# A change to a kernel

A Trainium2 kernel in Tile. Each change is traced through the code before it is run; then its result is given, and at the end why.

## The inputs

From the reference program:

~~~python
kernel_name = 'mk_perceiver_d1_seqx_r4_b6d09a'
~~~

The reference program's inputs, by name, type and shape:

~~~text
x: float32 [1, 128, 512]
ctx_2048: float32 [1, 12544, 512]
L0_xattn_Wq: float32 [512, 2048]
L0_xattn_Wk: float32 [512, 2048]
L0_xattn_Wv: float32 [512, 2048]
L0_xattn_Wo: float32 [2048, 512]
L0_attn_log_decay: float32 [16]
L0_attn_Wq: float32 [512, 512]
L0_attn_Wk: float32 [512, 512]
L0_attn_Wv: float32 [512, 512]
L0_attn_Wo: float32 [512, 512]
L0_attn_Wg1: float32 [512, 32]
L0_attn_Wg2: float32 [32, 512]
L0_attn_norm_w: float32 [512]
L0_ffn_w1: float32 [2048, 512]
L0_ffn_b1: float32 [2048]
L0_ffn_ln_g: float32 [2048]
L0_ffn_ln_b: float32 [2048]
L0_ffn_w2: float32 [512, 2048]
L0_ffn_b2: float32 [512]
~~~

## The kernel

This version passes the check below.

~~~python
from contextlib import ExitStack
import concourse.bass as bass
import concourse.tile as tile
from concourse import bass_isa, mybir
from concourse.masks import make_identity
from concourse._compat import with_exitstack
F32 = mybir.dt.float32
F32R = mybir.dt.float32r
BF16 = mybir.dt.bfloat16
I32 = mybir.dt.int32
AF = mybir.ActivationFunctionType
ALU = mybir.AluOpType
AX = mybir.AxisListType
P = 128
D = 512
NC = D // P
H = 16
HD = 128
LHD = D // H
G = 4
NG = H // G
S = 12544
NP = S // (2 * P)
FF = 2048
NF = FF // P
EPS = 1e-5
MAGIC = 12582912.0
@with_exitstack
def tile_perceiver_layer(
    ctx: ExitStack,
    tc: tile.TileContext,
    x: bass.AP,
    c: bass.AP,
    cT: bass.AP,
    x_wq: bass.AP,
    x_wkT: bass.AP,
    x_wv: bass.AP,
    x_wo: bass.AP,
    log_decay: bass.AP,
    a_wq: bass.AP,
    a_wk: bass.AP,
    a_wv: bass.AP,
    a_wo: bass.AP,
    a_wg1: bass.AP,
    a_wg2: bass.AP,
    a_norm_w: bass.AP,
    w1T: bass.AP,
    b1: bass.AP,
    ln_g: bass.AP,
    ln_b: bass.AP,
    w2T: bass.AP,
    b2: bass.AP,
    out: bass.AP,
):
    nc = tc.nc
    PSUM = bass.MemoryType.PSUM
    const = ctx.enter_context(tc.tile_pool(name="const", bufs=1))
    small = ctx.enter_context(tc.tile_pool(name="small", bufs=8))
    dram = ctx.enter_context(tc.tile_pool(name="dram", bufs=1, space=bass.MemoryType.DRAM))
    x0 = const.tile([P, D], F32, name="x0")
    nc.sync.dma_start(out=x0, in_=x)
    x1 = const.tile([P, D], F32, name="x1")
    ident = const.tile([P, P], F32, name="ident")
    make_identity(nc, ident)
    def col(name):
        return small.tile([P, 1], F32, tag="col_" + name, name=name)
    def row_rsqrt(src, mult=1.0):
        t = small.tile(list(src.shape), F32, tag="rsq", name="rsq")
        nc.vector.tensor_scalar(t, src, mult, EPS, ALU.mult, ALU.add)
        nc.scalar.activation(t, t, AF.Sqrt)
        r = small.tile(list(src.shape), F32, tag="rsr", name="rsr")
        nc.vector.reciprocal(r, t)
        return r
    def layernorm(dst, src, width):
        n = width // 512
        st = small.tile([P, n, 6], F32, tag="bn", name="bn")
        for i in range(n):
            nc.vector.bn_stats(out=st[:, i, :], in_=src[:, i * 512 : (i + 1) * 512])
        mv = small.tile([P, 2], F32, tag="mv", name="mv")
        nc.vector.bn_aggr(out=mv, in_=st)
        r = row_rsqrt(mv[:, 1:2])
        nc.vector.tensor_scalar(dst, src, mv[:, 0:1], r, ALU.subtract, ALU.mult)
    sc_d = [[dram.tile([P, 2, 1024], F32, name=f"sc{i}_{f}") for f in range(2)] for i in range(NP)]
    S1, S2, S3, S4, A11, A12, A22, A21 = range(8)
    B11, B21, B22, T1, T2, T3, T4 = range(7)
    att = ExitStack()
    ctp = att.enter_context(tc.tile_pool(name="ct", bufs=2))
    kqx = ExitStack()
    kqp = kqx.enter_context(tc.tile_pool(name="kq", bufs=1, side="right"))
    kqh = [[kqp.tile([P, 2, 512], F32R, name=f"kqh{f}_{s}") for s in range(7)] for f in range(2)]
    kql = [[kqp.tile([P, 2, 512], F32R, name=f"kql{f}_{s}") for s in range(7)] for f in range(2)]
    def load_ct(i):
        raw = ctp.tile([P, 8, 2, P], F32, tag="raw", name="ctr", bufs=1)
        nc.sync.dma_start(out=raw[:, A11:, :, :], in_=cT[i])
        return raw
    def split_ct(raw):
        r = lambda s: raw[:, s, :, :]
        nc.vector.tensor_tensor(r(S1), r(A21), r(A22), ALU.add)
        nc.vector.tensor_tensor(r(S3), r(A11), r(A21), ALU.subtract)
        nc.vector.tensor_tensor(r(S2), r(S1), r(A11), ALU.subtract)
        nc.vector.tensor_tensor(r(S4), r(A12), r(S2), ALU.subtract)
        hi = ctp.tile([P, 7, 2, P], F32R, tag="hi", name="cth")
        lo = ctp.tile([P, 7, 2, P], F32R, tag="lo", name="ctl")
        nc.scalar.copy(hi, raw[:, :7, :, :])
        nc.vector.tensor_tensor(lo, raw[:, :7, :, :], hi, ALU.subtract)
        return hi, lo
    with tc.tile_pool(name="pro", bufs=3) as pro, tc.tile_pool(name="pro1", bufs=1) as pro1, tc.tile_pool(
        name="ps_pro", bufs=2, space=PSUM
    ) as ps_pro:
        def load_w(h2):
            hs = slice(h2 * 256, (h2 + 1) * 256)
            wq = pro.tile([P, NC, 256], F32, tag="wq", name="wq")
            nc.sync.dma_start(out=wq, in_=x_wq[:, hs].rearrange("(c p) e -> p c e", p=P))
            wk = pro.tile([P, 2, D], F32, tag="wk", name="wk")
            nc.sync.dma_start(out=wk, in_=x_wkT[hs, :].rearrange("(h p) d -> p h d", p=P))
            return wq, wk
        ws = [load_w(h2) for h2 in range(3)]
        raw0 = load_ct(0)
        xn = pro.tile([P, D], F32, tag="qT", name="xn", bufs=2)
        layernorm(xn, x0, D)
        xnT = pro1.tile([P, NC, P], F32, name="xnT")
        pt = ps_pro.tile([P, NC, P], F32, tag="q", name="pt")
        for i in range(NC):
            nc.tensor.transpose(pt[:, i, :], xn[:, i * P : (i + 1) * P], ident)
        nc.vector.tensor_copy(xnT, pt)
        def project_q(wq):
            pq = ps_pro.tile([P, 2, P], F32, tag="q", name="pq")
            for j in range(2):
                for cc in range(NC):
                    nc.tensor.matmul(
                        pq[:, j, :],
                        lhsT=wq[:, cc, j * HD : (j + 1) * HD],
                        rhs=xnT[:, cc, :],
                        start=(cc == 0),
                        stop=(cc == NC - 1),
                    )
            qT = pro.tile([P, 2, P], F32, tag="qT", name="qT", bufs=2)
            nc.scalar.mul(qT, pq, HD**-0.5)
            return qT
        def project_k(h2, wk, qT, rawb):
            pk = ps_pro.tile([P, 2, 2, 256], F32, tag="k", name="pk")
            for cc in range(NC):
                for j in range(2):
                    nc.tensor.matmul(
                        pk[:, cc // 2, cc % 2, j * P : (j + 1) * P],
                        lhsT=wk[:, j, cc * P : (cc + 1) * P],
                        rhs=qT[:, j, :],
                        start=True,
                        stop=True,
                    )
            g, o = h2 // 2 % 2, h2 % 2 * 256
            nc.scalar.copy(rawb[:, :, g, :, o : o + 256], pk)
        def operands(f, rawb):
            b11, b12, b21, b22 = (rawb[:, a, b, :, :] for a in range(2) for b in range(2))
            def put(s, v):
                hi, lo = kqh[f][s], kql[f][s]
                nc.scalar.copy(hi, v)
                nc.vector.tensor_tensor(lo, v, hi, ALU.subtract)
            put(B11, b11)
            t1 = ctp.tile([P, 2, 512], F32, tag="hi", name="t1")
            nc.vector.tensor_tensor(t1, b12, b11, ALU.subtract)
            t2 = ctp.tile([P, 2, 512], F32, tag="lo", name="t2")
            nc.vector.tensor_tensor(t2, b22, t1, ALU.subtract)
            put(T2, t2)
            nc.vector.tensor_tensor(t2, b21, t2, ALU.subtract)
            put(T1, t1)
            nc.vector.tensor_tensor(t1, b22, b12, ALU.subtract)
            put(T3, t1)
            put(B21, b21)
            put(T4, t2)
            put(B22, b22)
        qT = project_q(ws[0][0])
        for h2 in range(8):
            if h2 + 3 < 8:
                ws.append(load_w(h2 + 3))
            nxt = project_q(ws[h2 + 1][0]) if h2 + 1 < 8 else None
            if h2 % 4 == 0:
                rawb = pro1.tile([P, 2, 2, 2, 512], F32, tag="rawb", name="rawb")
            project_k(h2, ws[h2][1], qT, rawb)
            qT = nxt
            if h2 % 4 == 3:
                operands(h2 // 4, rawb)
            if h2 == 3:
                cur = split_ct(raw0)
    mbp = att.enter_context(tc.tile_pool(name="mb", bufs=1))
    mb = [mbp.tile([P, 1024], F32, name=f"mb{f}") for f in range(2)]
    iop = att.enter_context(tc.tile_pool(name="io", bufs=3))
    p1 = ExitStack()
    mxp = p1.enter_context(tc.tile_pool(name="mx", bufs=1))
    mx = [mxp.tile([P, 1024], F32, name=f"mx{f}") for f in range(2)]
    tmp = p1.enter_context(tc.tile_pool(name="tmp", bufs=1))
    psx = ExitStack()
    ps_s = psx.enter_context(tc.tile_pool(name="ps_s", bufs=8, space=PSUM))
    def scores(i, f, hi, lo):
        def product(ps, a, b, first):
            n = 0
            for cc in range(2):
                for lt, rt in ((lo, kqh), (hi, kql), (hi, kqh)):
                    nc.tensor.matmul(
                        ps, lhsT=lt[:, a, cc, :], rhs=rt[f][b][:, cc, :], start=(first and n == 0), stop=(n == 5),
                        skip_group_check=True,
                    )
                    n += 1
            return ps
        def bank():
            return ps_s.tile([P, 512], F32, tag="s", name="ps")
        so = iop.tile([P, 2, 1024], F32, tag="io", name="so")
        c11, c12, c21, c22 = (so[:, j, b * 512 : (b + 1) * 512] for j in range(2) for b in range(2))
        p1s = tmp.tile([P, 512], F32, tag="p1", name="p1s")
        u2 = tmp.tile([P, 512], F32, tag="u2", name="u2")
        u3 = tmp.tile([P, 512], F32, tag="u3", name="u3")
        p1 = product(bank(), A11, B11, True)
        nc.scalar.copy(p1s, p1)
        p6 = product(bank(), S2, T2, True)
        nc.vector.tensor_tensor(u2, p6, p1s, ALU.add)
        p7 = product(bank(), S3, T3, True)
        nc.vector.tensor_tensor(u3, p7, u2, ALU.add)
        p5 = product(bank(), S1, T1, True)
        nc.vector.tensor_tensor(c22, p5, u3, ALU.add)
        p4 = product(bank(), A22, T4, True)
        nc.vector.tensor_tensor(c21, p4, u3, ALU.add)
        product(p1, A12, B21, False)
        nc.scalar.copy(c11, p1)
        product(p5, S4, B22, False)
        def finish():
            nc.vector.tensor_tensor(c12, p5, u2, ALU.add)
            if i == 0:
                nc.vector.tensor_tensor(mx[f], so[:, 0, :], so[:, 1, :], ALU.max)
            else:
                for j in range(2):
                    nc.vector.tensor_tensor(mx[f], mx[f], so[:, j, :], ALU.max)
            nc.sync.dma_start(out=sc_d[i][f], in_=so)
        return finish
    units = [(i, f) for i in range(NP - 2) for f in range(2)]
    units += [(i, f) for f in range(2) for i in (NP - 2, NP - 1)]
    cts = {0: cur}
    last = None
    for i, f in units:
        if i + 1 not in cts and i + 1 < NP:
            raw = load_ct(i + 1)
        last = scores(i, f, *cts[i])
        if (i, f) != units[-1]:
            last()
        if i + 1 not in cts and i + 1 < NP and (f == 1 or i == NP - 2):
            cts[i + 1] = split_ct(raw)
        if (i, f) == (NP - 1, 0):
            nc.gpsimd.partition_all_reduce(mb[0], mx[0], P, bass_isa.ReduceOp.max)
    kqx.close()
    prx = ExitStack()
    prp = prx.enter_context(tc.tile_pool(name="pr", bufs=2, side="right", reuse_waits="tile"))
    def load_pair(i, f):
        si = iop.tile([P, 2, 1024], F32, tag="io", name="si")
        nc.sync.dma_start(out=si, in_=sc_d[i][f])
        raw = ctp.tile([P, 2, D], F32, tag="raw", name="cr", bufs=1)
        nc.sync.dma_start(out=raw, in_=c[i])
        hi = ctp.tile([P, 2, D], F32R, tag="hi", name="ch")
        lo = ctp.tile([P, 2, D], F32R, tag="lo", name="cl")
        return si, hi, lo, raw
    def split_pair(si, hi, lo, raw):
        nc.scalar.copy(hi, raw)
        nc.vector.tensor_tensor(lo, raw, hi, ALU.subtract)
    def soften(si, j, f):
        s = si[:, j, :]
        nc.vector.tensor_tensor(s, s, mb[f], ALU.subtract)
        nc.scalar.activation(s, s, AF.Exp)
        ph = prp.tile([P, 1024], F32R, tag="ph", name="ph")
        nc.scalar.copy(ph, s)
        return s, ph
    def split(pr, ph):
        pl = prp.tile([P, 1024], F32R, tag="pl", name="pl")
        nc.vector.tensor_tensor(pl, pr, ph, ALU.subtract)
        return pl
    def weigh(pu, j, ch, cl, ph, pl, first, last):
        for b in range(2):
            for cc in range(NC):
                cs = slice(cc * P, (cc + 1) * P)
                bs = slice(b * 512, (b + 1) * 512)
                for n, (lt, rt) in enumerate(((cl, ph), (ch, pl), (ch, ph))):
                    nc.tensor.matmul(
                        pu[b][cc], lhsT=lt[:, j, cs], rhs=rt[:, bs], start=(first and n == 0), stop=(last and n == 2)
                    )
    steps = [(f, i, j) for f in range(2) for i in range(NP) for j in range(2)]
    pairs, soft = {}, {}
    def prefetch(k):
        if k < len(steps):
            f, i, j = steps[k]
            if j == 0:
                pairs[f, i] = load_pair(i, f)
    def start(k):
        if k < len(steps):
            f, i, j = steps[k]
            if j == 0:
                split_pair(*pairs[f, i])
            soft[k] = soften(pairs[f, i][0], j, f)
    prefetch(0)
    start(0)
    last()
    psx.close()
    nc.gpsimd.partition_all_reduce(mb[1], mx[1], P, bass_isa.ReduceOp.max)
    p1.close()
    keep = ExitStack()
    keepp = keep.enter_context(tc.tile_pool(name="keep", bufs=1))
    uT = [keepp.tile([P, NC, 1024], F32, name=f"uT{f}") for f in range(2)]
    lsum = [keepp.tile([P, 1024], F32, name=f"lsum{f}") for f in range(2)]
    rl = [keepp.tile([P, 1024], F32, name=f"rl{f}") for f in range(2)]
    with tc.tile_pool(name="ps_u", bufs=1, space=PSUM, reuse_waits="tile") as ps_u:
        prefetch(2)
        for k, (f, i, j) in enumerate(steps):
            first, last = i == 0 and j == 0, i == NP - 1 and j == 1
            pr, ph = soft.pop(k)
            pl = split(pr, ph)
            start(k + 1)
            prefetch(k + 3)
            if first:
                pu = [[ps_u.tile([P, 512], F32, name=f"pu{b}_{cc}") for cc in range(NC)] for b in range(2)]
                nc.vector.tensor_copy(lsum[f], pr)
            else:
                nc.vector.tensor_tensor(lsum[f], lsum[f], pr, ALU.add)
            weigh(pu, j, pairs[f, i][1], pairs[f, i][2], ph, pl, first, last)
            if last:
                for b in range(2):
                    for cc in range(NC):
                        dst = uT[f][:, cc, b * 512 : (b + 1) * 512]
                        if cc % 2 == 0:
                            nc.vector.tensor_copy(dst, pu[b][cc])
                        else:
                            nc.scalar.copy(dst, pu[b][cc])
                nc.gpsimd.partition_all_reduce(rl[f], lsum[f], P, bass_isa.ReduceOp.add)
            if i == 2 and j == 0 and f == 1:
                nc.vector.reciprocal(rl[0], rl[0])
    nc.vector.reciprocal(rl[1], rl[1])
    prx.close()
    wpool = ctx.enter_context(tc.tile_pool(name="w", bufs=4, side="right"))
    ps_s = ctx.enter_context(tc.tile_pool(name="ps_o", bufs=1, space=PSUM))
    ps_t = ctx.enter_context(tc.tile_pool(name="ps_t", bufs=2, space=PSUM))
    ps_v = ctx.enter_context(tc.tile_pool(name="ps_v", bufs=2, space=PSUM))
    ps_m = ctx.enter_context(tc.tile_pool(name="ps_m", bufs=2, space=PSUM))
    def by_cols(w, g):
        t = wpool.tile([P, NC, 512], F32, tag="w", name="w")
        nc.sync.dma_start(out=t, in_=w[:, g * 512 : (g + 1) * 512].rearrange("(c p) e -> p c e", p=P))
        return t
    def by_rows(w, g):
        t = wpool.tile([P, 4, D], F32, tag="w", name="w")
        nc.sync.dma_start(out=t, in_=w[g * 512 : (g + 1) * 512, :].rearrange("(h p) d -> p h d", p=P))
        return t
    def transpose_into(dst, src, n):
        for i0 in range(0, n, 4):
            k = min(4, n - i0)
            pt = ps_t.tile([P, 4, P], F32, tag="t", name="pt")
            for i in range(k):
                nc.tensor.transpose(pt[:, i, :], src[:, (i0 + i) * P : (i0 + i + 1) * P], ident)
            if (i0 // 4) % 2 == 0:
                nc.vector.tensor_copy(dst[:, i0 : i0 + k, :], pt[:, :k, :])
            else:
                nc.scalar.copy(dst[:, i0 : i0 + k, :], pt[:, :k, :])
    po = ps_s.tile([P, 2, 512], F32, tag="s", name="po")
    with tc.tile_pool(name="heads", bufs=2) as heads:
        cTs = {}
        def values(g):
            f, b = g // 2, g % 2
            wv = by_cols(x_wv, g)
            pc = ps_m.tile([P, G, P], F32, tag="m", name="pc")
            for j in range(G):
                for cc in range(NC):
                    nc.tensor.matmul(
                        pc[:, j, :],
                        lhsT=wv[:, cc, j * HD : (j + 1) * HD],
                        rhs=uT[f][:, cc, b * 512 + j * P : b * 512 + (j + 1) * P],
                        start=(cc == 0),
                        stop=(cc == NC - 1),
                    )
            cTs[g] = heads.tile([P, G, P], F32, tag="cT", name="cTg")
            nc.vector.tensor_tensor(
                cTs[g].rearrange("p a b -> p (a b)"), pc.rearrange("p a b -> p (a b)"),
                rl[f][:, b * 512 : (b + 1) * 512], ALU.mult,
            )
        def outs(g):
            wo = by_rows(x_wo, g)
            for j in range(G):
                h = g * G + j
                nc.tensor.matmul(po[:, 0, :], lhsT=cTs[g][:, j, :], rhs=wo[:, j, :], start=(h == 0), stop=(h == H - 1))
        for g in range(NG + 1):
            if g < NG:
                values(g)
            if g > 0:
                outs(g - 1)
    nc.vector.tensor_tensor(x1, po[:, 0, :], x0, ALU.add)
    keep.close()
    att.close()
    post = ctx.enter_context(tc.tile_pool(name="post", bufs=1))
    a_w = [by_rows(w, 0) for w in (a_wq, a_wk, a_wv, a_wo)]
    wg1 = post.tile([P, NC, P], F32, name="wg1")
    nc.gpsimd.memset(wg1, 0.0)
    nc.sync.dma_start(out=wg1[:, :, :LHD], in_=a_wg1.rearrange("(c p) k -> p c k", p=P))
    wg2 = post.tile([P, D], F32, name="wg2")
    nc.gpsimd.memset(wg2, 0.0)
    nc.sync.dma_start(out=wg2[:LHD, :], in_=a_wg2)
    ld = post.tile([P, H], F32, name="ld")
    nc.sync.dma_start(out=ld, in_=log_decay.partition_broadcast(P))
    w1 = [post.tile([P, FF], F32, name=f"w1_{i}") for i in range(NC)]
    for i in range(NC):
        nc.sync.dma_start(out=w1[i], in_=w1T[i * P : (i + 1) * P, :])
    w2 = [post.tile([P, 4, D], F32, name=f"w2_{i}") for i in range(4)]
    for i in range(4):
        nc.sync.dma_start(out=w2[i], in_=w2T[i * 512 : (i + 1) * 512, :].rearrange("(f p) d -> p f d", p=P))
    rows = {}
    rpool = ctx.enter_context(tc.tile_pool(name="rows", bufs=1))
    for name, ap, n in (("nw", a_norm_w, D), ("b2", b2, D), ("b1", b1, FF), ("lg", ln_g, FF), ("lb", ln_b, FF)):
        rows[name] = rpool.tile([P, n], F32, name="row_" + name)
        nc.sync.dma_start(out=rows[name], in_=ap.partition_broadcast(P))
    di = post.tile([P, P], I32, name="di")
    nc.gpsimd.iota(di, pattern=[[1, P]], base=0, channel_multiplier=-1)
    df = post.tile([P, P], F32, name="df")
    nc.vector.tensor_copy(df, di)
    nc.vector.tensor_scalar_max(df, df, 0.0)
    decay = post.tile([P, H, P], F32, tag="decay_h", name="decay")
    for h in range(H):
        nc.scalar.activation(decay[:, h, :], df, AF.Exp, scale=ld[:, h : h + 1])
    nc.gpsimd.affine_select(
        out=decay, in_=decay, pattern=[[0, H], [1, P]], compare_op=ALU.is_ge, fill=0.0, base=0, channel_multiplier=-1
    )
    work = ctx.enter_context(tc.tile_pool(name="work", bufs=1, side="right"))
    ones = post.tile([P, P], F32, name="ones")
    nc.gpsimd.memset(ones, 1.0)
    def weight_quant(tiles, engine, name):
        parts = post.tile([P, 2, 2], F32, name=name + "_parts")
        for i, t in enumerate(tiles):
            nc.vector.tensor_reduce(
                parts[:, i // 2, i % 2 : i % 2 + 1], t, AX.XY if len(t.shape) == 3 else AX.X, ALU.add,
                apply_absolute_value=True,
            )
        part = post.tile([P, 2], F32, name=name + "_part")
        nc.vector.tensor_reduce(part, parts, AX.X, ALU.add)
        pt = ps_v.tile([P, 2], F32, tag="v", name="pt")
        nc.tensor.matmul(pt, lhsT=ones, rhs=part, start=True, stop=True)
        m = post.tile([P, 1], F32, name=name + "_m")
        nc.vector.tensor_reduce(m, pt, AX.X, ALU.add)
        nc.vector.tensor_scalar(m, m, 1.0 / (FF * D), EPS, ALU.mult, ALU.max)
        s = post.tile([P, 1], F32, name=name + "_s")
        nc.vector.reciprocal(s, m)
        for t in tiles:
            engine.tensor_scalar(t, t, s, MAGIC, ALU.mult, ALU.add)
            engine.tensor_scalar(t, t, MAGIC + 1.0, MAGIC - 1.0, ALU.min, ALU.max)
            engine.tensor_scalar(t, t, -MAGIC, 1.0, ALU.add, ALU.mult)
        return m
    m1 = weight_quant(w1, nc.vector, "wq1")
    m2 = weight_quant(w2, nc.gpsimd, "wq2")
    wq, wk, wv, wo = a_w
    xa = work.tile([P, D], F32, tag="xa", name="xa")
    layernorm(xa, x1, D)
    xaT = work.tile([P, NC, P], F32, tag="xaT", name="xaT")
    transpose_into(xaT, xa, NC)
    def project_T(w):
        pp = ps_m.tile([P, NC, P], F32, tag="m", name="pp")
        for e in range(NC):
            for cc in range(NC):
                nc.tensor.matmul(
                    pp[:, e, :],
                    lhsT=w[:, cc, e * P : (e + 1) * P],
                    rhs=xaT[:, cc, :],
                    start=(cc == 0),
                    stop=(cc == NC - 1),
                )
        return pp
    def project(lhsT, w, n):
        pp = ps_v.tile([P, D], F32, tag="v", name="pp")
        for i in range(n):
            nc.tensor.matmul(pp, lhsT=lhsT[:, i, :], rhs=w[:, i, :], start=(i == 0), stop=(i == n - 1))
        return pp
    qd = post.tile([P, NC, 4, P], F32, name="qd")
    nc.gpsimd.memset(qd, 0.0)
    pq = project_T(wq)
    for r in range(4):
        rr = slice(r * LHD, (r + 1) * LHD)
        nc.scalar.activation(qd[rr, :, r, :], pq[rr, :, :], AF.Silu)
    kT = work.tile([P, NC, P], F32, tag="kT", name="kT")
    nc.scalar.activation(kT, project_T(wk), AF.Silu)
    v = work.tile([P, D], F32, tag="v", name="v")
    nc.scalar.activation(v, project(xaT, wv, NC), AF.Silu)
    pg = ps_m.tile([P, P], F32, tag="m", name="pg")
    for cc in range(NC):
        nc.tensor.matmul(pg, lhsT=wg1[:, cc, :], rhs=xaT[:, cc, :], start=(cc == 0), stop=(cc == NC - 1))
    g1T = work.tile([P, P], F32, tag="g1T", name="g1T")
    nc.vector.tensor_copy(g1T, pg)
    pgate = ps_v.tile([P, D], F32, tag="v", name="pgate")
    nc.tensor.matmul(pgate, lhsT=g1T, rhs=wg2, start=True, stop=True)
    gate = work.tile([P, D], F32, tag="gate", name="gate")
    nc.scalar.activation(gate, pgate, AF.Sigmoid)
    po2 = ps_s.tile([P, 2, 512], F32, tag="s", name="po2")
    for e in range(NC):
        psc = ps_m.tile([P, 4, P], F32, tag="m", name="psc")
        nc.tensor.matmul(psc, lhsT=kT[:, e, :], rhs=qd[:, e, :, :], start=True, stop=True)
        sc = work.tile([P, 4, P], F32, tag="sc", name="sc", bufs=2)
        nc.vector.tensor_tensor(sc, psc, decay[:, 4 * e : 4 * e + 4, :], ALU.mult)
        for r in range(4):
            cs = slice((4 * e + r) * LHD, (4 * e + r + 1) * LHD)
            nc.tensor.matmul(po2[:, 0, cs], lhsT=sc[:, r, :], rhs=v[:, cs], start=True, stop=True)
    og = work.tile([P, D], F32, tag="og", name="og")
    nc.vector.tensor_tensor(og, po2[:, 0, :], gate, ALU.mult)
    sq = work.tile([P, D], F32, tag="sq", name="sq")
    nc.vector.tensor_tensor(sq, og, og, ALU.mult)
    ss = small.tile([P, H], F32, tag="ss", name="ss")
    nc.vector.tensor_reduce(ss, sq.rearrange("p (h e) -> p h e", h=H), AX.X, ALU.add)
    rg = row_rsqrt(ss, 1.0 / LHD)
    ogh = og.rearrange("p (h e) -> p h e", h=H)
    nc.vector.tensor_tensor(ogh, ogh, rg.unsqueeze(2).broadcast_to([P, H, LHD]), ALU.mult)
    nc.vector.tensor_tensor(og, og, rows["nw"], ALU.mult)
    ogT = work.tile([P, NC, P], F32, tag="ogT", name="ogT")
    transpose_into(ogT, og, NC)
    x2 = post.tile([P, D], F32, name="x2")
    nc.vector.tensor_tensor(x2, project(ogT, wo, NC), x1, ALU.add)
    def rms_quant(y, width, m, name):
        sq = work.tile([P, width], F32, tag="hT", name="qsq")
        sm = col("sm")
        nc.scalar.activation(sq, y, AF.Square, accum_out=sm)
        r = row_rsqrt(sm, 1.0 / width)
        nc.vector.tensor_scalar_mul(y, y, r)
        am = col("am")
        nc.vector.tensor_reduce(am, y, AX.X, ALU.max, apply_absolute_value=True)
        nc.vector.tensor_scalar_max(am, am, EPS)
        s = col("s")
        nc.vector.reciprocal(s, am)
        nc.vector.tensor_scalar_mul(s, s, 127.0)
        nc.vector.tensor_scalar(y, y, s, MAGIC, ALU.mult, ALU.add)
        nc.vector.tensor_scalar(y, y, MAGIC + 127.0, MAGIC - 128.0, ALU.min, ALU.max)
        nc.vector.tensor_scalar_add(y, y, -MAGIC)
        dq = col("dq")
        nc.vector.tensor_scalar(dq, am, m, 1.0 / 127.0, ALU.mult, ALU.mult)
        return dq
    xf = work.tile([P, D], F32, tag="xa", name="xf")
    layernorm(xf, x2, D)
    dq1 = rms_quant(xf, D, m1, "q1")
    xfT = work.tile([P, NC, P], F32, tag="xaT", name="xfT")
    transpose_into(xfT, xf, NC)
    hb = post.tile([P, FF], F32, tag="decay_h", name="hb")
    for f in range(4):
        fs = slice(f * 512, (f + 1) * 512)
        ph = ps_m.tile([P, 512], F32, tag="m", name="ph")
        for cc in range(NC):
            nc.tensor.matmul(ph, lhsT=xfT[:, cc, :], rhs=w1[cc][:, fs], start=(cc == 0), stop=(cc == NC - 1))
        nc.vector.scalar_tensor_tensor(hb[:, fs], ph, dq1, rows["b1"][:, fs], ALU.mult, ALU.add)
        nc.scalar.activation(hb[:, fs], hb[:, fs], AF.Silu)
        nc.scalar.activation(hb[:, fs], hb[:, fs], AF.Gelu)
    layernorm(hb, hb, FF)
    nc.vector.tensor_tensor(hb, hb, rows["lg"], ALU.mult)
    nc.vector.tensor_tensor(hb, hb, rows["lb"], ALU.add)
    dq2 = rms_quant(hb, FF, m2, "q2")
    hT = work.tile([P, NF, P], F32, tag="hT", name="hT")
    transpose_into(hT, hb, NF)
    py = ps_v.tile([P, D], F32, tag="v", name="py")
    for f in range(NF):
        nc.tensor.matmul(py, lhsT=hT[:, f, :], rhs=w2[f // 4][:, f % 4, :], start=(f == 0), stop=(f == NF - 1))
    y = work.tile([P, D], F32, tag="y", name="y")
    nc.vector.scalar_tensor_tensor(y, py, dq2, rows["b2"], ALU.mult, ALU.add)
    nc.vector.tensor_tensor(y, y, x2, ALU.add)
    nc.sync.dma_start(out=out, in_=y)
def kernel(
    x, ctx_2048, L0_xattn_Wq, L0_xattn_Wk, L0_xattn_Wv, L0_xattn_Wo, L0_attn_log_decay, L0_attn_Wq, L0_attn_Wk,
    L0_attn_Wv, L0_attn_Wo, L0_attn_Wg1, L0_attn_Wg2, L0_attn_norm_w, L0_ffn_w1, L0_ffn_b1, L0_ffn_ln_g,
    L0_ffn_ln_b, L0_ffn_w2, L0_ffn_b2,
):
    import numpy as np
    import concourse.bacc as bacc
    from concourse.bass_utils import run_bass_kernel_spmd
    context = np.asarray(ctx_2048)[0].reshape(NP, P, 2, NC, P)
    given = {
        "x": np.asarray(x)[0],
        "c": context.reshape(NP, P, 2, D),
        "cT": context.transpose(0, 4, 2, 3, 1).reshape(NP, P, 4, 2, P)[:, :, [0, 1, 3, 2]],
        "x_wq": L0_xattn_Wq,
        "x_wkT": np.asarray(L0_xattn_Wk).T,
        "x_wv": L0_xattn_Wv,
        "x_wo": L0_xattn_Wo,
        "log_decay": L0_attn_log_decay,
        "a_wq": L0_attn_Wq,
        "a_wk": L0_attn_Wk,
        "a_wv": L0_attn_Wv,
        "a_wo": L0_attn_Wo,
        "a_wg1": L0_attn_Wg1,
        "a_wg2": L0_attn_Wg2,
        "a_norm_w": L0_attn_norm_w,
        "w1T": np.asarray(L0_ffn_w1).T,
        "b1": L0_ffn_b1,
        "ln_g": L0_ffn_ln_g,
        "ln_b": L0_ffn_ln_b,
        "w2T": np.asarray(L0_ffn_w2).T,
        "b2": L0_ffn_b2,
    }
    nc = bacc.Bacc("TRN2", target_bir_lowering=False, num_devices=1)
    arrays, args = {}, []
    for name, a in given.items():
        a = np.ascontiguousarray(a)
        arrays[f"in_{name}_dram"] = a
        args.append(nc.dram_tensor(f"in_{name}_dram", a.shape, mybir.dt.from_np(a.dtype), kind="ExternalInput").ap())
    args.append(nc.dram_tensor("out_0_dram", (P, D), F32, kind="ExternalOutput").ap())
    with tile.TileContext(nc) as tc:
        tile_perceiver_layer(tc, *args)
    r = run_bass_kernel_spmd(nc, [arrays], core_ids=[0])
    return r.results[0]["out_0_dram"].reshape(1, P, D)
~~~

## The check

Each version is built for the chip and then run in the instruction-level simulator with its race detector on. The run must end, and the outputs must be finite and agree with the reference within bounds. A version can fail by a data race, a semaphore race, a deadlock, NaN or inf, wrong values, a read of memory that it has not written, or a refusal by the build. The simulator fills memory that was never written with NaN and refuses most reads of bytes that still belong to an earlier tile. Tile gives a tile its slot at its first write; tiles of one tag take their slots in the order in which the code first writes them, while other ready work may be reordered; a deadlock over slots is found when the kernel is built.

## Change 1, to the kernel above

~~~diff
--- before.py
+++ after.py
@@ -593,7 +593,7 @@
         arrays[f"in_{name}_dram"] = a
         args.append(nc.dram_tensor(f"in_{name}_dram", a.shape, mybir.dt.from_np(a.dtype), kind="ExternalInput").ap())
     args.append(nc.dram_tensor("out_0_dram", (P, D), F32, kind="ExternalOutput").ap())
-    with tile.TileContext(nc) as tc:
+    with tile.TileContext(nc, linearize=True) as tc:
         tile_perceiver_layer(tc, *args)
     r = run_bass_kernel_spmd(nc, [arrays], core_ids=[0])
     return r.results[0]["out_0_dram"].reshape(1, P, D)
~~~

### Trace

1. The diff has one hunk. `tile.TileContext(nc)` becomes `tile.TileContext(nc, linearize=True)`. No buffer, bank, shape, tag, index or semaphore is named by it. It touches the order in which every instruction of `tile_perceiver_layer` is placed, and so every tag whose slots rotate.

2. Meaning of the flag. The builder's code for `linearize` is left out, and the Trainium skill does not say what it does. The name reads as one line of instructions in code order. The passing version lets other ready work go past an instruction whose slot is not free. The question is whether any first write stands in the code ahead of the last reader of the tile whose slot it needs. Under code order such a write could never be placed.

3. Prologue, pool `pro`, `bufs=3`. `ws = [load_w(h2) for h2 in range(3)]` writes wq0..wq2 and wk0..wk2. Tags `wq` and `wk` each have all 3 slots in use.
   Then `qT = project_q(ws[0][0])` reads wq0 for the last time, before the loop.
   Trip h2=0: `if h2 + 3 < 8: ws.append(load_w(h2 + 3))` comes first. Its wq3 needs wq0's slot, and wq0's readers are all earlier in the code, so this is fine. Its wk3 needs wk0's slot.
   The reader of wk0 is `project_k(h2, ws[h2][1], qT, rawb)`, through `lhsT=wk[:, j, cc * P : (cc + 1) * P]`. It stands after the load in the same trip.
   So the DMA `nc.sync.dma_start(out=wk, ...)` for wk3 waits for the release of wk0. That release waits for the 8 matmuls of `project_k(0)`, and in code order those wait behind the DMA. This is a cycle.

4. Could wk0 be free earlier, or could a fourth slot exist? `wk = pro.tile([P, 2, D], F32, tag="wk", name="wk")` has no `bufs` of its own, so the pool's 3 apply. No other line writes tag `wk`. Four tiles (wk0, wk1, wk2, wk3) are live at that point, and wk1 and wk2 are unread too. In the passing version the matmuls are on another engine and are ready, so they go first and free wk0. The same pattern recurs at h2=1 (wk4 against wk1) and up to h2=4 (wk7 against wk4). The cycle follows the source order and not timing.

5. Tag `qT`, `bufs=2`: xn, qT0, qT1. qT1 takes xn's slot, and xn's transposes are earlier. At h2=1, qT2 takes qT0's slot after `project_k(0)`. Code order suits it.

6. Tags `hi`/`lo`, `bufs=2`. `operands(0)` writes t1 and t2, then `split_ct(raw0)` takes the second slots. `operands(1)` reuses the slots of the first t1 and t2, whose readers are done. During scoring, `split_ct(raw)` for i+1 follows `scores(i, 1, ...)`, leaving pair i and pair i+1 in two slots. This closes.

7. Tag `raw`, `bufs=1`. `load_ct(1)` is written at (0,0) and again at (0,1), the first copy being unread. raw0 was read by `split_ct(raw0)`. In the weighing phase, at k=1, `start(2)` splits pair 1 before `prefetch(4)` loads pair 2. No reader stands behind its overwrite.

8. Tag `io`, `bufs=3`. At k=1, si0 is still read by the `lsum` add after `prefetch(4)`. The live tiles are si0, si1 and si2, which is exactly 3. At k=3, si3 takes si0's slot after k=1's add. Tag `ph`, `bufs=2`: `start(k + 1)` writes the second while `weigh` still has the first. ph of k+2 comes one trip later. Both close.

9. PSUM. `ps_s` has 8 banks, and each unit takes p1, p6, p7, p5, p4. The deferred `last()` reads p5 of the final unit before `psx.close()`. The `pu` tiles of f=1 are written after the copies out of f=0. Tag `w`, `bufs=4`: the four `a_w` loads follow the last `outs`. None of these needs reordering.

10. Weighing. Data and arithmetic are unchanged, and stricter order creates no race. The only place found that depends on reordering is the `wk` ring of step 3, met first at h2=0. With total code order it is certain, and it is found when the kernel is built. The remaining doubt is whether the flag orders across engines or only within each queue: with order kept only per queue, the sync DMA could wait while the tensor queue runs on. The forecast is a slot deadlock at wk3.

Verdict before the run: it deadlocks (chance of passing: 10 in 100).

### Result

The version deadlocked.

~~~text
DeadlockException: Deadlock detected!
Tile wk_257 (needed by I-258, InstDMACopy from kernel.py::115) is waiting for a slot of tag 'wk' (without tag= or offset=, a tile's tag is its name) of pool 'pro' (bufs=3); all of that tag's slots are held by wk_214, wk_218, wk_222.
If the tiles on a line above must be live at the same time, raise bufs= for their tag or give some of them another tag.
  line 596, in kernel: with tile.TileContext(nc, linearize=True) as tc:
~~~

## Trying a fix

Step 3 of the trace found this fault: the message's wk_257 is wk3, and the holders wk_214, wk_218 and wk_222 are wk0 to wk2 of `bufs=3`. The repair must place each load behind the `project_k` that last reads the slot.

~~~diff
--- before.py
+++ after.py
@@ -172,10 +172,10 @@
         qT = project_q(ws[0][0])
         for h2 in range(8):
-            if h2 + 3 < 8:
-                ws.append(load_w(h2 + 3))
             nxt = project_q(ws[h2 + 1][0]) if h2 + 1 < 8 else None
             if h2 % 4 == 0:
                 rawb = pro1.tile([P, 2, 2, 2, 512], F32, tag="rawb", name="rawb")
             project_k(h2, ws[h2][1], qT, rawb)
+            if h2 + 3 < 8:
+                ws.append(load_w(h2 + 3))
             qT = nxt
             if h2 % 4 == 3:
~~~

Every wk load now follows the last reader of the slot it takes, and `project_q` still finds `ws[h2 + 1]`, since three pairs are loaded before the loop. No tile grows, so SBUF and PSUM totals stay. The remaining risk is a later ring or pool handover that the first deadlock hid; recounting `raw`, `io`, `hi`, `ph`, `pl`, `cT`, `w` and the PSUM tags finds none that needs reordering. Chance of passing: 87 in 100.

The patched version passed the check.

The pass confirms that moving the loads cures the deadlock with `linearize=True` kept, and that no later ring deadlocks; it was not run on a chip. It gives up having the h2+3 load, `wq` included, ahead of the trip's `project_q` and `project_k`. "The repair must place each load behind the `project_k`" is too strong: a fourth `wk` slot would also meet the slot rule. No run tested its space.

## Why change 1 failed

The deciding rule is that four `wk` tiles must be live at one point of the code order while three slots exist. The tile and slot counts come from the code and the message. That the flag forbids passing over a blocked instruction follows from the message, since its implementation is not printed. Before the change, the scheduler could place the ready `project_k(0)` matmuls ahead of the waiting DMA.

On a chip. The build stops while the instructions are being ordered, so no program exists and nothing reaches a chip.

The trace in hindsight. Step 3 decided it. Step 4's recurrence holds in the code, from wk4 against wk1 at h2=1 up to wk7 against wk4 at h2=4; the failing build stopped at the first.

Step 6 is false in one detail: "`split_ct(raw)` for i+1 follows `scores(i, 1, ...)`". NP is 49, and for i=47 the condition `(f == 1 or i == NP - 2)` makes the split follow `scores(47, 0, ...)`. Two slots still suffice there.

Steps 2 and 10 rested on a guess about the unprinted flag. The first result settles the doubt: the DMA was not allowed to wait while the tensor work ran on. The patched version keeps the flag and passes, which bears out the finding of steps 5 to 9 that the other tags suit code order.

To carry over. When a Tile kernel is switched to strict code order, check for each rotating tag that the last reader of the tile being replaced stands before the new tile's first write. In strict code order, a prefetch of depth `bufs` placed ahead of the current trip's reader of the tile being replaced needs, for example, one slot more or a move behind that reader.
